# A change to a kernel

A Trainium2 kernel in raw Bass. Each change is traced through the code before it is run; then its result is given, and at the end why.

## The inputs

From the reference program:

~~~python
kernel_name = 'mk_decoder_postln_d1_seqx_r4_81aeb2'
~~~

The reference program's inputs, by name, type and shape:

~~~text
x: float32 [8, 112, 256]
ctx_1024: float32 [8, 375, 256]
mask_1x1xSxS2_ik0: int32 [1, 1, 112, 375]
L0_attn_w_qkv: float32 [256, 3072]
L0_attn_w_out: float32 [1024, 256]
L0_attn_b_out: float32 [256]
L0_xattn_Wq: float32 [256, 256]
L0_xattn_bq: float32 [256]
L0_xattn_Wk: float32 [256, 256]
L0_xattn_bk: float32 [256]
L0_xattn_Wv: float32 [256, 256]
L0_xattn_bv: float32 [256]
L0_xattn_Wo: float32 [256, 256]
L0_xattn_bo: float32 [256]
L0_ffn_up: float32 [8, 512, 256]
L0_ffn_gate: float32 [8, 512, 256]
L0_ffn_down: float32 [8, 256, 512]
L0_ffn_router: float32 [8, 256]
L0_ffn_w_up_s: float32 [512, 256]
L0_ffn_w_gate_s: float32 [512, 256]
L0_ffn_w_down_s: float32 [256, 512]
~~~

## The kernel

This version passes the check below. Parts that the changes do not touch are left out, as marked.

~~~python
from contextlib import ExitStack
import concourse.bass as bass
from concourse import mybir
dt = mybir.dt
F32, F32R, BF16, I32, U32 = dt.float32, dt.float32r, dt.bfloat16, dt.int32, dt.uint32
ALU = mybir.AluOpType
ACT = mybir.ActivationFunctionType
AX = mybir.AxisListType
B, S, C = 8, 112, 256
KC = C // 128
H = 16
D1 = 64
INNER = H * D1
G1 = 4
S2 = 375
KT = 3
SK = S2 // KT
D2 = C // H
VP = 32
E, HID = 8, 512
HT = HID // 128
T = B * S
TILE = 128
ROUTED_TILES = (T - E) // TILE + E
EPS = 1e-5
MASKED = 1e30
STRIPS = 4
GROUPS = H // STRIPS
SLOTS = B * GROUPS
RING = 2 * STRIPS
FEWEST_TILES = -(-T // TILE)
EXTRA_TILES = ROUTED_TILES - FEWEST_TILES
PAIRS = B // 2
NT = T // TILE
S_PAIR = 2 * S
WARM = 3
def build(nc, a, out):
    ctx = ExitStack()
    with ctx:
        def sb(name, shape, d=F32):
            return ctx.enter_context(nc.sbuf_tensor(name, shape, d))
        def sem(name):
            return ctx.enter_context(nc.semaphore(name))
        def sems(name, n):
            return [sem(f"{name}_{j}") for j in range(n)]
        bank = [ctx.enter_context(nc.psum_tensor(f"bank{j}", [128, 512], F32)) for j in range(8)]
        slots_x = nc.dram_tensor("slots_x", (ROUTED_TILES * TILE, C), F32, kind="Internal").ap()
        slots_s = nc.dram_tensor("slots_s", (ROUTED_TILES * TILE, C + 1), F32, kind="Internal").ap()
        ident = sb("ident", [128, 128])
        minus_half = sb("minus_half", [128, 1])
        xres = sb("xres", [128, NT, C])
        x2T = sb("x2T", [128, KC, T])
        wx = sb("wx", [128, 4, KC, C])
        cols = sb("cols", [128, 2, KC])
        rows = sb("rows", [128, 3, C])
        ybuf = sb("ybuf", [128, 2, C])
        stats = sb("stats", [128, 2, 6])
# ... lines 58 to 63 left out
        dns = sb("dns", [128, HT, C])
        blank = sb("blank", [128, C + 1])
        ids = sb("ids", [128, 2], U32)
        UG, DN = KC * 2 * HID, HT * C
        ARENA = E * (UG + DN)
        arena = sb("arena", [128, ARENA])
        top = [0]
        def carve(n):
            top[0] += n
            assert top[0] <= ARENA
            return arena[:, top[0] - n:top[0]]
# ... lines 75 to 77 left out
        v1 = [carve(INNER)[0:S] for _ in range(2)]
        qT = [carve(8 * S_PAIR).rearrange("p (k n) -> p k n", k=8) for _ in range(2)]
        kT = [carve(8 * S_PAIR).rearrange("p (k n) -> p k n", k=8) for _ in range(2)]
        oT1 = carve(8 * T).rearrange("p (k n) -> p k n", k=8)
        by_expert = arena[:, :].rearrange("p (e n) -> p e n", e=E)
        ug = by_expert[:, :, 0:UG].rearrange("p e (k n) -> p e k n", k=KC)
        dn = by_expert[:, :, UG:UG + DN].rearrange("p e (k n) -> p e k n", k=HT)
        nm1 = sb("nm1", [S, H])
        rs1 = sb("rs1", [S, H])
        rc1 = sb("rc1", [S, H])
        mid = sb("mid", [128, 1, 2 * KC * S2])
        ctxT = mid[:, 0, :].rearrange("p (b k n) -> p b k n", b=2, k=KC)
        kT2 = sb("kT2", [128, 2, KC, S2])
        qz = sb("qz", [128, 2, KC, 2, 2, S])
        v2_all = sb("v2", [128, 2 * KT * H * VP])
        v2 = v2_all[0:SK, :].rearrange("p (b k h d) -> p b k h d", b=2, k=KT, h=H)
        qscale = sb("qscale", [128, 2, S_PAIR])
        parity = sb("parity", [128, 2])
        x1T = sb("x1T", [128, KC, T])
        p2_all = sb("p2", [128, RING * S2])
        p2 = [p2_all[0:S, j * S2:(j + 1) * S2] for j in range(RING)]
        pT_all = sb("pT2", [128, RING * KT * S])
        pT2 = pT_all[:, :].rearrange("p (r t n) -> p r t n", r=RING, t=KT)
        nm2 = nm1[0:S, :]
        oT2 = sb("oT2", [128, 4, S])
        o2 = sb("o2", [S, C])
        rc2 = rc1[0:S, :]
        on2T = x1T
        mask_i = sb("mask_i", [S, S2], I32)
        mask0 = sb("mask0", [S, S2])
        allm = sb("allm", [S, 1])
        anym = sb("anym", [S, 1])
        anyw = oT2[0:S, :, :].rearrange("p k n -> p (k n)")[:, 0:128]
        bias = mask0
        p1 = [p2_all[0:S, j * G1 * S:(j + 1) * G1 * S].rearrange("p (k n) -> p k n", k=G1) for j in range(4)]
        pT1 = [pT_all[0:S, j * G1 * S:(j + 1) * G1 * S].rearrange("p (k n) -> p k n", k=G1) for j in range(4)]
        SH = 4 * TILE
# ... lines 115 to 143 left out
        hrT = spent[:, 2 * C:2 * C + HID].rearrange("p (k n) -> p k n", k=HT)
        gr = p2_all[:, 2 * C:2 * C + HID]
        zr = p2_all[:, 0:C]
        shared_r = p2_all[:, 4 * C:5 * C + 1]
        fin = [p2_all[:, j * C:(j + 1) * C] for j in (6, 7)]
        ysh = v2_all[:, 0:NT * (C + 1)].rearrange("p (b n) -> p b n", b=NT)
        mv3 = used[:, 640:642]
        st3 = used[:, 704:710]
# ... lines 152 to 159 left out
        zeroed = sem("zeroed")
        qk_pe, qk_sb, v1_pe, v1_sb = sem("qk_pe"), sem("qk_sb"), sem("v1_pe"), sem("v1_sb")
        scores1 = sems("scores1", 4)
        max1, norm1, turn1, pt1 = sem("max1"), sem("norm1"), sem("turn1"), sem("pt1")
        exp1 = sems("exp1", 4)
        rcp1 = sem("rcp1")
        pv1 = sems("pv1", 2)
        ot1 = sems("ot1", 2)
        wout1 = sem("wout1")
        xb1 = sem("xb1")
        y1, st1, ag1, ve1, rstd1, x1_done = (sem(n) for n in ("y1", "st1", "ag1", "ve1", "rstd1", "x1_done"))
        ctx_loaded = sems("ctx_loaded", 2)
        prep = sem("prep")
        q_any = sem("q_any")
        v2_ones = sem("v2_ones")
        xb2 = sem("xb2")
        x1t_pe, x1t_sb, q_pe, q_sb = (sem(n) for n in ("x1t_pe", "x1t_sb", "q_pe", "q_sb"))
        k_pe, k_sb, v_pe, v_sb = sem("k_pe"), sem("k_sb"), sem("v_pe"), sem("v_sb")
        scores2, max2, exp2, turn2 = sem("scores2"), sem("max2"), sem("exp2"), sem("turn2")
        pt2_act, pt2_dve = sem("pt2_act"), sem("pt2_dve")
        pv2 = sem("pv2")
        ot2 = sem("ot2")
        on_pe, rc_done, on_sb, ont_pe, ont_sb = (sem(n) for n in ("on_pe", "rc_done", "on_sb", "ont_pe", "ont_sb"))
        wo_pe = sem("wo_pe")
        y2, st2, ag2, ve2, rstd2, x2_done = (sem(n) for n in ("y2", "st2", "ag2", "ve2", "rstd2", "x2_done"))
        x2t_pe, x2t_sb = sem("x2t_pe"), sem("x2t_sb")
        lgt_sb = sem("lgt_sb")
        s_logit, s_route, s_incl, s_eload = sem("s_logit"), sem("s_route"), sem("s_incl"), sem("s_eload")
        sh_gu, sh_g, sh_h, sh_y, sh_ysb = (sem(n) for n in ("sh_gu", "sh_g", "sh_h", "sh_y", "sh_ysb"))
        scattered, tokens, shared_out = sem("scattered"), sem("tokens"), sem("shared_out")
        xs_loaded, shared_in = sem("xs_loaded"), sem("shared_in")
        xst_pe, xst_sb, gu_pe, g_sb, h_sb, ht_pe, ht_sb, yr_pe = (
            sem(n) for n in ("xst_pe", "xst_sb", "gu_pe", "g_sb", "h_sb", "ht_pe", "ht_sb", "yr_pe"))
        sum3, ids_sb, stats3, aggr3, ve3s, rstd3, done3, stored = (
            sem(n) for n in ("sum3", "ids_sb", "stats3", "aggr3", "ve3s", "rstd3", "done3", "stored"))
        PE_S1, PE_J1, PE_T1, PE_U1, PE_W1 = bank[0:2], bank[2:4], bank[4], bank[5:7], bank[7]
        PE_S2, PE_V2, PE_M2 = bank[0:STRIPS], bank[5], bank[6]
        PE_T2 = (bank[4], bank[7], PE_S2[0], PE_S2[1])
        PE_L2 = PE_S2[2]
        def head1(g, n):
            return 2 * G1 * (g // 2) + 2 * n + g % 2
        ROUTE_ONEHOT, ROUTE_SLOTS, ROUTE_EXPERTS = 4, 13 + NT, 19 + NT
        def routed_tiles(eng):
            eng.wait_ge(s_route, ROUTE_EXPERTS)
            return eng.value_load(extra_i[0:1, 0:1], min_val=0, max_val=EXTRA_TILES) + FEWEST_TILES
        def width(grp):
            return min(SH, T - grp * SH)
        block = ctx.enter_context(nc.Block())
        @block.sync
        def _(sp):
# ... lines 210 to 218 left out
            for j, n in enumerate(("b_out", "bv", "bo")):
                sp.dma_start(rows[:, j, :], a[n].to_broadcast([128, C])).then_inc(w_loaded["small"], 16)
            sp.dma_start(mask_i[:], a["mask"]).then_inc(w_loaded["mask"], 16)
            sp.dma_start(cols[:, 0, :], a["bq"]).then_inc(w_loaded["small"], 16)
            sp.dma_start(cols[:, 1, :], a["bk"]).then_inc(w_loaded["small"], 16)
            sp.dma_start(routerT[:], a["router"]).then_inc(w_loaded["small"], 16)
            for j, n in enumerate(("wq", "wk", "wv", "wo")):
                sp.dma_start(wx[:, j], a[n]).then_inc(w_loaded["small"], 16)
            for p in range(2):
                sp.dma_start(ctxT[:, p], a["ctxT"][p]).then_inc(ctx_loaded[p], 16)
            sp.dma_start(ugs[:], a["ug"][E]).then_inc(w_loaded["shared"], 16)
            sp.dma_start(dns[:], a["dn"][E]).then_inc(w_loaded["shared"], 16)
            sp.wait_ge(consts, 3)
            for t in range(ROUTED_TILES):
                sp.dma_start(slots_x[t * TILE:(t + 1) * TILE, :], blank[:, 0:C]).then_inc(zeroed, 16)
            for t in range(ROUTED_TILES):
                sp.dma_start(slots_s[t * TILE:(t + 1) * TILE, :], blank[:]).then_inc(zeroed, 16)
            def load_ctx(b):
                sp.wait_ge(v_pe, (b - 2) * KT + KT)
                sp.dma_start(ctxT[:, b % 2], a["ctxT"][b]).then_inc(ctx_loaded[b % 2], 16)
            load_ctx(2)
            sp.wait_ge(wout1, NT)
# ... lines 241 to 245 left out
            def load_tile(t):
                sp.dma_start(xs, slots_x[bass.ds(t * TILE, TILE), :]).then_inc(xs_loaded, 16)
            def load_shared(t):
                sp.dma_start(shared_r, slots_s[bass.ds(t * TILE, TILE), :]).then_inc(shared_in, 16)
# ... lines 250 to 267 left out
            sp.wait_ge(stored, tiles * 16)
            sp.sem_inc(pause, 1)
        @block.gpsimd
        def _(g):
            g.memset(ident[:], 0.0).then_inc(consts, 1)
            g.memset(minus_half[:], -0.5).then_inc(consts, 1)
            g.memset(blank[:, 0:C], 0.0)
            g.iota(blank[:, C:C + 1], pattern=[[0, 1]], base=1 << 20, channel_multiplier=1,
                   allow_small_or_imprecise_dtypes=True).then_inc(consts, 1)
            g.wait_ge(consts, 3)
            g.affine_select(out=ident[:], in_=ident[:], compare_op=ALU.not_equal, fill=1.0, base=0,
                            pattern=[[-1, 128]], channel_multiplier=1).then_inc(consts, 1)
            g.wait_ge(consts, 4)
            g.memset(ones[:], 1.0).then_inc(consts, 1)
            g.memset(v2_all[:], 0.0).then_inc(v2_ones, 1)
            g.wait_ge(v2_ones, 1)
            g.memset(v2[:, :, :, :, D2:D2 + 1], 1.0).then_inc(v2_ones, 1)
            g.wait_ge(consts, 5)
            g.iota(steps7[:], pattern=[[TILE, 7]], base=0, channel_multiplier=0,
                   allow_small_or_imprecise_dtypes=True).then_inc(consts, 1)
            g.iota(eidx[:], pattern=[[1, E]], base=0, channel_multiplier=0,
                   allow_small_or_imprecise_dtypes=True).then_inc(consts, 1)
            g.iota(tiles_i[:], pattern=[[1, ROUTED_TILES]], base=0, channel_multiplier=0,
                   allow_small_or_imprecise_dtypes=True).then_inc(consts, 1)
            g.wait_ge(w_loaded["x"], 16)
            g.wait_ge(w_loaded["small"], 16 * 10)
            def root(p, done):
                g.tensor_tensor(rstd[:, p:p + 1], veps[:, p:p + 1], minus_half[:], ALU.pow).then_inc(done, 1)
            for t in range(NT):
                if t >= 2:
                    g.wait_ge(y1, t - 1)
                g.tensor_tensor(xb[:, t % 2], xres[:, t], rows[:, 0], ALU.add).then_inc(xb1, 1)
                if t >= 1:
                    g.wait_ge(ve1, t)
# ... lines 302 to 304 left out
            def add_bo(t):
                g.wait_ge(x1_done, t + 1)
                if t < 2:
                    g.wait_ge(y1, NT)
                else:
                    g.wait_ge(y2, t - 1)
                g.tensor_tensor(xb[:, t % 2], xres[:, t], rows[:, 2], ALU.add).then_inc(xb2, 1)
            add_bo(0)
            add_bo(1)
# ... lines 314 to 327 left out
            g.iota(ysh[:, :, C:C + 1], pattern=[[TILE, NT]], base=0, channel_multiplier=1,
                   allow_small_or_imprecise_dtypes=True).then_inc(tokens, 1)
            g.wait_ge(tokens, 1)
            for b in range(NT):
# ... lines 332 to 335 left out
            def root3(t, p):
                g.wait_ge(ve3s, t + 1)
                g.tensor_tensor(rs3[:, p:p + 1], ve3[:, p:p + 1], minus_half[:], ALU.pow).then_inc(rstd3, 1)
            def to_out(t, p):
                g.wait_ge(done3, t + 1)
                g.sem_inc(pause, 1)
                g.indirect_dma_start(flat, bass.IndirectOffsetOnAxis(ids[:, p:p + 1], 0), fin[p], None,
                                     bounds_check=T - 1, oob_is_err=False).then_inc(stored, 16)
# ... lines 344 to 349 left out
        def _(pe):
            def project_qk(n):
                i, u = n // 8, n % 8
                if i == 0:
                    if n == 0:
                        pe.wait_ge(xT_loaded[0], 16)
                    if n > 0:
                        pe.wait_ge(w_qk[u], 16)
                elif n == 8:
                    pe.wait_ge(xT_loaded[1], 16)
                if n in (8, 9) or n >= 8 and u in (4, 5) or n >= 16 and u in (0, 1):
                    pe.wait_ge(v1_sb, 2 * (n // 4) - 2 + n % 2 + 1)
                elif n >= 2:
                    pe.wait_ge(qk_sb, n - 1)
                J = PE_J1[n % 2]
                for m in range(2):
                    if n == 0:
                        pe.wait_ge((w_first, w_qk[0])[m], 16)
                    for k in range(KC):
                        mm = pe.matmul(J[:, m * S_PAIR:(m + 1) * S_PAIR], wqk[:, 2 * u + m, k, :], xT[:, i, k, :],
                                       start=(k == 0), stop=(k == KC - 1))
                mm.then_inc(qk_pe, 1)
# ... lines 372 to 400 left out
            def turn(g, b):
                if b == 0:
                    pe.wait_ge(consts, 4)
                pe.wait_ge(norm1, b * 4 + (g + 1))
                if b * 4 + g >= 1:
                    pe.wait_ge(pt1, b * 4 + g)
                for n in range(G1):
                    mm = pe.transpose(PE_T1[0:S, n * S:(n + 1) * S], p1[g][:, n, :], ident[0:S, 0:S])
                mm.then_inc(turn1, 1)
            def value1(pair, b):
# ... lines 411 to 415 left out
                for n in range(G1):
                    for g in (2 * pair, 2 * pair + 1):
                        h = head1(g, n)
                        col = (h // 2 % 4) * S
                        mm = pe.matmul(PE_U1[pair][64 * (h % 2):64 * (h % 2) + 64, col:col + S],
                                       v1[b % 2][:, h * D1:(h + 1) * D1], pT1[g][:, n, :], start=True, stop=True)
                mm.then_inc(pv1[pair], 1)
            def out1(t):
                pe.wait_ge(ot1[1], t + 2)
                pe.wait_ge(ot1[0], t + 2)
                if t == 0:
                    pe.wait_ge(w_loaded["out"], 16)
                    pe.wait_ge(prep, 7)
                else:
                    pe.wait_ge(y1, t)
                for k in range(8):
                    mm = pe.matmul(PE_W1[:, 0:C], oT1[:, k, t * TILE:(t + 1) * TILE], wout[:, k, :], start=(k == 0), stop=(k == 7))
                mm.then_inc(wout1, 1)
            def turn_x1(t, M=PE_M2):
                pe.wait_ge(x1_done, t + 1)
                for k in range(KC):
                    mm = pe.transpose(M[:, k * TILE:(k + 1) * TILE], xres[:, t, k * 128:(k + 1) * 128], ident[:])
                mm.then_inc(x1t_pe, 1)
            def project_q(i, M=PE_M2):
                pe.wait_ge(x1t_sb, 5 if i == 1 else min(-(-(i + 1) * S_PAIR // TILE), NT))
                for m in range(KC):
                    for k in range(KC):
                        mm = pe.matmul(M[:, m * S_PAIR:(m + 1) * S_PAIR], wx[:, 0, k, m * 128:(m + 1) * 128],
                                       x1T[:, k, i * S_PAIR:(i + 1) * S_PAIR], start=(k == 0), stop=(k == KC - 1))
                mm.then_inc(q_pe, 1)
            def project_k(m, b, M=PE_M2):
                if m == 0:
                    pe.wait_ge(ctx_loaded[b % 2], (b // 2 + 1) * 16)
                for k in range(KC):
                    mm = pe.matmul(M[:, 0:S2], wx[:, 1, k, m * 128:(m + 1) * 128], ctxT[:, b % 2, k, :],
                                   start=(k == 0), stop=(k == KC - 1))
                mm.then_inc(k_pe, 1)
            def project_v(t, b, M=PE_M2):
                for k in range(KC):
                    mm = pe.matmul(M[0:SK, 0:C], ctxT[:, b % 2, k, t * SK:(t + 1) * SK], wx[:, 2, k, :],
                                   start=(k == 0), stop=(k == KC - 1))
                mm.then_inc(v_pe, 1)
            def between1(b, c):
                J = PE_J1[c % 2]
                if b < B - 1 and c < 2:
                    project_v1(b + 1, c)
                elif b < B - 2:
                    project_qk(8 + 4 * b + c - 2)
                elif b == B - 2:
                    if c == 2:
                        pe.wait_ge(w_loaded["small"], 16 * 10)
                    if c < 4:
                        pe.wait_ge(v1_sb, 2 * B - 3 + c)
                        project_k(c - 2, 0, J)
                    else:
                        pe.wait_ge(k_sb, c - 3)
                        project_v(c - 4, 0, J)
                elif c < 2:
                    pe.wait_ge(v_sb, c + 1)
                    turn_x1(c, J)
                elif c == 2:
                    pe.wait_ge(x1t_sb, 1)
                    project_v(2, 0, J)
                elif c == 3:
                    project_q(0, J)
                elif c == 4:
                    pe.wait_ge(v_sb, KT)
                    project_k(0, 1, J)
                else:
                    pe.wait_ge(q_sb, 1)
                    project_k(1, 1, J)
            pe.wait_ge(consts, 3)
            for _ in range(WARM):
                pe.matmul(PE_M2[:, 0:C], blank[:, 0:128], blank[:, 0:C], start=True, stop=True)
            for n in range(8):
                project_qk(n)
            for c in range(2):
                project_v1(0, c)
            for b in range(B):
                score1(0, b)
                if b >= 2:
                    out1(b - 2)
                between1(b, 0)
                if b < 2:
                    between1(b, 1)
                score1(1, b)
                if b >= 2:
                    between1(b, 1)
                turn(0, b)
# ... lines 505 to 513 left out
                if b == 1:
                    pe.wait_ge(prep, 5)
                    pe.matmul(PE_W1[:, 0:S], anyw, ident[0:S, 0:S], start=True, stop=True).then_inc(q_any, 1)
            def score2(n):
                b, g = n // GROUPS, n % GROUPS
# ... lines 519 to 523 left out
                else:
                    pe.wait_ge(max2, n * STRIPS)
                if g == 0:
                    pe.wait_ge(q_sb, b // 2 + 1)
                    pe.wait_ge(k_sb, (b + 1) * KC)
                m, par = g // 2, g % 2
                for r in range(STRIPS):
                    rows_r = slice(32 * r, 32 * r + 32)
                    mm = pe.matmul(PE_S2[r][0:S, 0:S2], qz[rows_r, b // 2 % 2, m, par, b % 2, :], kT2[rows_r, b % 2, m, :],
                                   start=True, stop=True)
                mm.then_inc(scores2, 1)
            def turn2_(n, r):
                pe.wait_ge(exp2, n * STRIPS + r + 1)
                if n == 0 and r == 0:
                    pe.wait_ge(pt1, 4 * B)
                elif n == 0 and r == 1:
                    pe.wait_ge(y1, NT)
                elif r == 0:
                    pe.wait_ge(pt2_act, n * 3 - 2)
                elif r == 1:
                    pe.wait_ge(pt2_act, n * 3 - 1)
                elif n + 1 < SLOTS:
                    pe.wait_ge(max2, (n + 1) * STRIPS + r - 1)
                i = n * STRIPS + r
                for t in range(KT):
                    mm = pe.transpose(PE_T2[r][0:SK, t * S:(t + 1) * S], p2[i % RING][:, t * SK:(t + 1) * SK], ident[0:S, 0:S])
                mm.then_inc(turn2, 1)
            def value2(n):
                b, g = n // GROUPS, n % GROUPS
                pe.wait_ge(pt2_act, n * 3 + 3)
                pe.wait_ge(pt2_dve, n + 1)
                if g == 0:
                    pe.wait_ge(v_sb, b * KT + KT)
                    if b == 0:
                        pe.wait_ge(ot1[0], B)
                    else:
                        pe.wait_ge(ot2, b)
                for t in range(KT):
                    for r in range(STRIPS):
                        mm = pe.matmul(PE_V2[VP * r:VP * r + VP, g * S:(g + 1) * S], v2[:, b % 2, t, g * STRIPS + r, :],
                                       pT2[0:SK, (n * STRIPS + r) % RING, t, :], start=(t == 0), stop=(t == KT - 1))
                mm.then_inc(pv2, 1)
            def turn_o(b, M=PE_M2):
                pe.wait_ge(ot2, b + 1)
                for n in range(4):
                    mm = pe.transpose(M[0:S, n * 128:(n + 1) * 128], oT2[:, n, :], ident[:])
                mm.then_inc(on_pe, 1)
            def turn_on(b, M=PE_M2):
                pe.wait_ge(on_sb, b + 1)
                for k in range(KC):
                    mm = pe.transpose(M[:, k * S:(k + 1) * S], o2[:, k * 128:(k + 1) * 128], ident[0:S, 0:S])
                mm.then_inc(ont_pe, 1)
            def out2(t):
                pe.wait_ge(ont_sb, t + 2)
                for k in range(KC):
                    mm = pe.matmul(PE_M2[:, 0:C], on2T[:, k, t * TILE:(t + 1) * TILE], wx[:, 3, k, :], start=(k == 0), stop=(k == KC - 1))
                mm.then_inc(wo_pe, 1)
            def turn_x2(t, M=PE_L2):
                pe.wait_ge(x2_done, t + 1)
                for k in range(KC):
                    mm = pe.transpose(M[:, k * TILE:(k + 1) * TILE], xres[:, t, k * 128:(k + 1) * 128], ident[:])
                mm.then_inc(x2t_pe, 1)
            def between_first(g, place):
# ... lines 587 to 604 left out
            def between(n, place):
                b, g = n // GROUPS, n % GROUPS
                if place == 1:
                    pe.wait_ge(max2, n * STRIPS + 3)
                if b == 0:
                    between_first(g, place)
# ... lines 611 to 644 left out
            def lent_banks_back(n):
                b, g = n // GROUPS, n % GROUPS
                if n >= 2:
                    pe.wait_ge(pt2_act, (n - 1) * 3)
                    pe.wait_ge(pt2_dve, n - 1)
                if g == 1 and b >= 1:
                    pe.wait_ge(v_sb, b * KT + KT)
                if g == 2 and b >= 3:
                    pe.wait_ge(x2t_sb, b - 2)
                if g == 3 and b + 1 < B:
                    pe.wait_ge(v_sb, (b + 1) * KT + 1)
                if g == 0 and b >= 1:
                    pe.wait_ge(v_sb, b * KT + 2)
            for n in range(SLOTS):
                score2(n)
# ... lines 660 to 676 left out
            def logits_first():
                pe.wait_ge(x2t_sb, NT - 1)
                for k in range(KC):
                    for j in range(STRIPS):
                        n = len(range(j, NT - 1, STRIPS))
                        tokens = x2T[:, k, :].rearrange("p (t n) -> p t n", n=TILE)[:, j:NT - 1:STRIPS, :]
                        mm = pe.matmul(bank[0][32 * j:32 * j + 32, 0:n * TILE].rearrange("p (t n) -> p t n", n=TILE), routerT[:, k, :], tokens,
                                       start=(k == 0), stop=(k == KC - 1))
                mm.then_inc(s_logit, 1)
            def logits_rest():
                pe.wait_ge(x2t_sb, NT)
                j = (NT - 1) % STRIPS
                for k in range(KC):
                    mm = pe.matmul(bank[7][32 * j:32 * j + 32, 0:TILE], routerT[:, k, :], x2T[:, k, (NT - 1) * TILE:T],
                                   start=(k == 0), stop=(k == KC - 1))
                mm.then_inc(s_logit, 1)
            def turn_logits(half):
                pe.wait_ge(lgt_sb, half + 1)
                n = 32 * min(STRIPS, NT - half * STRIPS)
                mm = pe.transpose(bank[6][:, half * 128:half * 128 + n], lgT[0:n, half * TILE:(half + 1) * TILE], ident[0:n, 0:n])
                if half:
                    mm.then_inc(s_logit, 1)
            def shared(n, part, ks=range(KC)):
                if part == 0 and n >= 2 and ks[0] == 0:
                    pe.wait_ge(sh_h, n - 1)
                grp, m = n // HT, n % HT
                for k in ks:
                    mm = pe.matmul(bank[2 + 2 * (n % 2) + part][:, 0:width(grp)], ugs[:, k, part * HID + m * 128:part * HID + (m + 1) * 128],
                                   x2T[:, k, grp * SH:grp * SH + width(grp)], start=(k == 0), stop=(k == KC - 1))
                if k == KC - 1:
                    mm.then_inc(sh_gu, 1)
            def shared_down(grp):
                pe.wait_ge(sh_h, (grp + 1) * HT)
                for n in range(width(grp) // TILE):
                    t = grp * 4 + n
                    if t >= 2:
                        pe.wait_ge(sh_ysb, t - 1)
                    for m in range(HT):
                        mm = pe.matmul(bank[6 + t % 2][:, 0:C], hTs[:, m, n * TILE:(n + 1) * TILE], dns[:, m, :],
                                       start=(m == 0), stop=(m == HT - 1))
                    mm.then_inc(sh_y, 1)
# ... lines 718 to 739 left out
            pe.matmul(bank[1][:, NT * E:2 * NT * E], ones[:], onehot.rearrange("p b e -> p (b e)"),
                      start=True, stop=True).then_inc(s_incl, 1)
            shared(2, 1, range(1, 2))
            for n in (3, 4):
# ... lines 744 to 750 left out
            XB, GB, UB, HB, YB = bank[0], bank[2], bank[4], bank[1], bank[6]
            def head_tile(t, first):
                pe.wait_ge(xs_loaded, t * 16 + 16)
                if not first:
                    pe.wait_ge(xst_sb, t)
                for k in range(KC):
                    mm = pe.transpose(XB[:, k * 128:(k + 1) * 128], xs[:, k * 128:(k + 1) * 128], ident[:])
                mm.then_inc(xst_pe, 1)
            def gate(t, e, first):
                pe.wait_ge(xst_sb, t + 1)
                if not first:
                    pe.wait_ge(g_sb, t)
                for k in range(KC):
                    mm = pe.matmul(GB[:, :], xsT[:, k, :], arena[:, bass.ds(e[k], HID)], start=(k == 0), stop=(k == KC - 1))
                mm.then_inc(gu_pe, 1)
            def up(t, e):
                for k in range(KC):
                    mm = pe.matmul(UB[:, :], xsT[:, k, :], arena[:, bass.ds(e[KC + k], HID)], start=(k == 0), stop=(k == KC - 1))
                mm.then_inc(gu_pe, 1)
            def turn_h(t, first):
                pe.wait_ge(h_sb, t + 1)
                if not first:
                    pe.wait_ge(ht_sb, t)
                for m in range(HT):
                    mm = pe.transpose(HB[:, m * 128:(m + 1) * 128], hr[:, m * 128:(m + 1) * 128], ident[:])
                mm.then_inc(ht_pe, 1)
            def down(t, e, first):
                pe.wait_ge(ht_sb, t + 1)
                if first:
                    pe.wait_ge(sh_ysb, NT)
                else:
                    pe.wait_ge(sum3, t)
                for m in range(HT):
                    mm = pe.matmul(YB[:, 0:C], hrT[:, m, :], arena[:, bass.ds(e[m], C)], start=(m == 0), stop=(m == HT - 1))
                mm.then_inc(yr_pe, 1)
            def of_expert(t, offsets):
                e = pe.value_load(expert[0:1, bass.ds(t, 1)], min_val=0, max_val=E - 1)
                return [pe.snap(e * (UG + DN) + o) for o in offsets]
            def gates_ups(t):
                return of_expert(t, [part * HID + k * 2 * HID for part in range(2) for k in range(KC)])
            def downs(t):
                return of_expert(t, [UG + m * C for m in range(HT)])
            head_tile(0, True)
            e = gates_ups(0)
            shared(7, 0)
            shared(7, 1)
            pe.wait_ge(w_experts, 32 * E)
            pe.wait_ge(sh_h, 7)
            gate(0, e, True)
            shared_down(1)
            up(0, e)
            head_tile(1, False)
            def step(t, first, last):
                e = gates_ups(t + 1)
                gate(t + 1, e, False)
                d = downs(t)
                turn_h(t, first)
                up(t + 1, e)
                if not last:
                    head_tile(t + 2, False)
                down(t, d, first)
            step(0, True, False)
            with pe.Fori(1, tiles - 2) as t:
                step(t, False, False)
            step(tiles - 2, False, True)
            d = downs(tiles - 1)
            turn_h(tiles - 1, False)
            down(tiles - 1, d, False)
        @block.scalar
        def _(act):
            def evac_v(c, b):
                act.wait_ge(v1_pe, 2 * b + c + 1)
                if b >= 2:
                    act.wait_ge(pv1[1], b - 1)
                act.activation(v1[b % 2][:, 512 * c:512 * (c + 1)], PE_J1[c][0:S, :], ACT.Copy).then_inc(v1_sb, 1)
            def exps(g, b):
                act.wait_ge(max1, b * 4 + (g + 1))
                if b >= 1:
                    act.wait_ge(turn1, b * 4 + (g - 3))
                for n in range(G1):
                    h = G1 * g + n
                    e = act.activation(p1[g][:, n, :], PE_S1[g % 2][0:S, n * S:(n + 1) * S], ACT.Exp,
                                       bias=nm1[:, h:h + 1], accum_out=rs1[:, h:h + 1])
                e.then_inc(exp1[g], 1)
            def evac_o(half, b):
                act.wait_ge(pv1[half], b + 1)
                act.activation(oT1[:, 4 * half:4 * half + 4, b * S:(b + 1) * S],
                               PE_U1[half][:, 0:4 * S].rearrange("p (k n) -> p k n", k=4), ACT.Copy).then_inc(ot1[half], 1)
            def evac_k(m, b, J=PE_M2):
                act.wait_ge(k_pe, b * KC + (m + 1))
                act.activation(kT2[:, b % 2, m, :], J[:, 0:S2], ACT.Identity, bias=cols[:, 1, m:m + 1]).then_inc(k_sb, 1)
            def evac_x1(t, M=PE_M2):
                act.wait_ge(x1t_pe, t + 1)
                act.activation(x1T[:, :, t * TILE:(t + 1) * TILE], M[:, 0:KC * TILE].rearrange("p (k n) -> p k n", k=KC),
                               ACT.Copy).then_inc(x1t_sb, 1)
            def evac_on(b):
                act.wait_ge(ont_pe, b + 1)
                act.activation(on2T[:, :, b * S:(b + 1) * S], PE_M2[:, 0:KC * S].rearrange("p (k n) -> p k n", k=KC),
                               ACT.Copy).then_inc(ont_sb, 1)
            def evac_x2(t, M=PE_L2):
                act.wait_ge(x2t_pe, t + 1)
                act.activation(x2T[:, :, t * TILE:(t + 1) * TILE], M[:, 0:KC * TILE].rearrange("p (k n) -> p k n", k=KC),
                               ACT.Copy).then_inc(x2t_sb, 1)
# ... lines 854 to 871 left out
                        evac_k(m, 0, PE_J1[m])
                evac_o(0, b)
                if b == B - 1:
                    evac_k(0, 1, PE_J1[0])
                    evac_k(1, 1, PE_J1[1])
                evac_o(1, b)
            def exps2(n, r):
                i = n * STRIPS + r
                act.wait_ge(max2, i + 1)
                act.activation(p2[i % RING], p2[i % RING], ACT.Exp, bias=nm2[:, i % H:i % H + 1], scale=-1.0).then_inc(exp2, 1)
            def evac_pt(n, r):
                i = n * STRIPS + r
                act.wait_ge(turn2, i + 1)
                if n >= 2:
                    act.wait_ge(pv2, n - 1)
                act.activation(pT2[0:SK, i % RING], PE_T2[r][0:SK, 0:KT * S].rearrange("p (k n) -> p k n", k=KT),
                               ACT.Copy).then_inc(pt2_act, 1)
            def before_exps(n):
                b, g = n // GROUPS, n % GROUPS
                if b == 0 and g >= 2:
                    evac_x1(g + 2)
                if g == 1 and 1 <= b < B - 1:
                    evac_k(0, b + 1)
            def between(n, place):
                b, g = n // GROUPS, n % GROUPS
                if (g, place) == (0, 1) and b == 0:
                    evac_x1(2)
                if (g, place) == (1, 0) and b == 0:
                    evac_x1(3)
                if (g, place) == (1, 0) and 1 <= b < B - 1:
                    evac_k(1, b + 1)
# ... lines 903 to 926 left out
            def evac_logits():
                act.wait_ge(s_logit, 1)
                act.activation(lgT[:, 0:TILE], bank[0][:, 0:TILE], ACT.Copy)
                n = 32 * ((NT - 1) % STRIPS)
                act.activation(lgT[0:n, TILE:2 * TILE], bank[0][0:n, TILE:2 * TILE], ACT.Copy).then_inc(lgt_sb, 1)
            def shared_silu(n):
                act.wait_ge(sh_gu, 2 * n + 1)
                if n >= 1:
                    act.wait_ge(sh_h, n)
                act.activation(gs[:, 0:width(n // HT)], bank[2 + 2 * (n % 2)][:, 0:width(n // HT)], ACT.Silu).then_inc(sh_g, 1)
            evac_logits()
            evac_on(B - 1)
            shared_silu(0)
            evac_x2(NT - 1, bank[1])
            for n in range(1, 2 * HT):
                shared_silu(n)
            def tile_silu(t, first):
                act.wait_ge(gu_pe, t * 2 + 1)
                if not first:
                    act.wait_ge(h_sb, t)
                act.activation(gr[:], bank[2][:], ACT.Silu).then_inc(g_sb, 1)
            def evac_h(t, first):
                act.wait_ge(ht_pe, t + 1)
                if not first:
                    act.wait_ge(yr_pe, t)
                act.activation(hrT, bank[1][:].rearrange("p (k n) -> p k n", k=HT), ACT.Copy).then_inc(ht_sb, 1)
            tiles = routed_tiles(act)
            tile_silu(0, True)
# ... lines 955 to 961 left out
        def _(v):
            def evac_qk(n):
                i, u = n // 8, n % 8
                v.wait_ge(qk_pe, n + 1)
                if i >= 2:
                    v.wait_ge(scores1[3], 2 * i - 2)
                dst = (qT if u < 4 else kT)[i % 2][:, 2 * (u % 4):2 * (u % 4) + 2, :]
                v.tensor_scalar(dst, PE_J1[n % 2][:, 0:2 * S_PAIR].rearrange("p (k n) -> p k n", k=2),
                                D1 ** -0.5 if u < 4 else 1.0, None, ALU.mult).then_inc(qk_sb, 1)
            def rowmax(g, b):
                v.wait_ge(scores1[g], b + 1)
                if b >= 1:
                    v.wait_ge(exp1[g], b)
                v.tensor_reduce(nm1[:, G1 * g:G1 * g + G1], PE_S1[g % 2][0:S, 0:G1 * S].rearrange("p (k n) -> p k n", k=G1),
                                AX.X, ALU.max, negate=True).then_inc(max1, 1)
            def normalise(g, b):
                c = slice(G1 * g, G1 * g + G1)
                v.wait_ge(exp1[g], b + 1)
                v.reciprocal(rc1[:, c], rs1[:, c]).then_inc(rcp1, 1)
                v.wait_ge(rcp1, b * 4 + (g + 1))
                v.tensor_tensor(p1[g], p1[g], rc1[:, c].unsqueeze(2).to_broadcast([S, G1, S]), ALU.mult).then_inc(norm1, 1)
            def evac_pt(g, b):
                v.wait_ge(turn1, b * 4 + (g + 1))
                if b >= 1:
                    v.wait_ge(pv1[g // 2], b)
                v.tensor_copy(pT1[g], PE_T1[0:S, 0:G1 * S].rearrange("p (k n) -> p k n", k=G1)).then_inc(pt1, 1)
            def layernorm_a(src, done, added, b, p, sy, ss, sa, sv):
                v.wait_ge(done, b + 1)
                v.wait_ge(added, b + 1)
                v.tensor_tensor(ybuf[:, p], src, xb[:, p], ALU.add).then_inc(sy, 1)
                v.wait_ge(sy, b + 1)
                v.bn_stats(stats[:, p], ybuf[:, p]).then_inc(ss, 1)
                v.wait_ge(ss, b + 1)
                v.sem_inc(pause, 1)
                v.bn_aggr(mv[:, p], stats[:, p]).then_inc(sa, 1)
                v.wait_ge(sa, b + 1)
                v.tensor_scalar(veps[:, p:p + 1], mv[:, p, 1:2], EPS, None, ALU.add).then_inc(sv, 1)
            def ln1_a(t):
                layernorm_a(PE_W1[:, 0:C], wout1, xb1, t, t % 2, y1, st1, ag1, ve1)
            def ln1_b(t):
                p = t % 2
                v.wait_ge(rstd1, t + 1)
                v.tensor_scalar(xres[:, t], ybuf[:, p], mv[:, p, 0:1], rstd[:, p:p + 1], ALU.subtract, ALU.mult).then_inc(x1_done, 1)
            def mask_bias():
                v.wait_ge(w_loaded["mask"], 16)
                v.tensor_scalar(mask0[:], mask_i[:], 0.0, None, ALU.is_equal).then_inc(prep, 1)
                v.wait_ge(prep, 1)
                v.tensor_reduce(allm[:], mask0[:], AX.X, ALU.min).then_inc(prep, 1)
                v.wait_ge(prep, 2)
                v.tensor_scalar(anym[:], allm[:], -1.0, 1.0, ALU.mult, ALU.add).then_inc(prep, 1)
                v.wait_ge(prep, 3)
                v.wait_ge(consts, 5)
                v.tensor_scalar(anyw, ones[0:S, :], anym[:], None, ALU.mult).then_inc(prep, 1)
                v.tensor_scalar(bias[:], mask0[:], anym[:], MASKED, ALU.mult, ALU.mult).then_inc(prep, 1)
            def query_scale():
                v.wait_ge(q_any, 1)
                v.wait_ge(consts, 4)
                v.tensor_reduce(parity[:], ident[:].rearrange("p (a two d) -> p two a d", two=2, d=D2), AX.XY, ALU.add).then_inc(prep, 1)
                v.wait_ge(prep, 6)
                for par in range(2):
                    last = v.tensor_scalar(qscale[:, par].rearrange("p (j n) -> p j n", j=2),
                                           PE_W1[:, 0:S].unsqueeze(1).to_broadcast([128, 2, S]),
                                           parity[:, par:par + 1], -D2 ** -0.5, ALU.mult, ALU.mult)
                last.then_inc(prep, 1)
            def evac_q(i, M=PE_M2):
                v.wait_ge(q_pe, i + 1)
                if i == 0:
                    v.wait_ge(prep, 7)
                if i >= 2:
                    v.wait_ge(scores2, (2 * i - 2) * GROUPS)
                for m in range(KC):
                    last = v.scalar_tensor_tensor(out=qz[:, i % 2, m].rearrange("p a j n -> p a (j n)"),
                                                  in0=M[:, m * S_PAIR:(m + 1) * S_PAIR].unsqueeze(1).to_broadcast([128, 2, S_PAIR]),
                                                  scalar=cols[:, 0, m:m + 1], in1=qscale[:], op0=ALU.add, op1=ALU.mult)
                last.then_inc(q_sb, 1)
            def evac_v(t, b, M=PE_M2):
                v.wait_ge(v_pe, b * KT + (t + 1))
                v.tensor_tensor(v2[:, b % 2, t, :, 0:D2], M[0:SK, 0:C].rearrange("p (h d) -> p h d", h=H),
                                rows[0:SK, 1, :].rearrange("p (h d) -> p h d", h=H), ALU.add).then_inc(v_sb, 1)
            for n in range(8):
                evac_qk(n)
            for b in range(B):
                rowmax(0, b)
                rowmax(1, b)
                normalise(0, b)
                if b >= 2:
                    ln1_a(b - 2)
                rowmax(2, b)
                normalise(1, b)
                if b == B - 1:
                    evac_pt(0, b)
                rowmax(3, b)
                if b < B - 1:
                    evac_pt(0, b)
# ... lines 1056 to 1081 left out
                if b == 1:
                    query_scale()
            def mask_and_max(n, r):
                i = n * STRIPS + r
                v.wait_ge(scores2, n + 1)
                if i >= RING:
                    v.wait_ge(turn2, i - RING + 1)
                v.sem_inc(pause, 1)
                v.tensor_tensor_reduce(p2[i % RING], PE_S2[r][0:S, 0:S2], bias[:], 1.0, 3e38, ALU.add, ALU.min,
                                       accum_out=nm2[:, i % H:i % H + 1]).then_inc(max2, 1)
            def evac_pt2(n):
                i = n * STRIPS + STRIPS - 1
                v.wait_ge(turn2, i + 1)
                if n >= 2:
                    v.wait_ge(pv2, n - 1)
                v.tensor_copy(pT2[0:SK, i % RING], PE_T2[STRIPS - 1][0:SK, 0:KT * S].rearrange("p (k n) -> p k n", k=KT)).then_inc(pt2_dve, 1)
            def evac_ot(b):
                v.wait_ge(pv2, GROUPS * (b + 1))
                if b >= 1:
                    v.wait_ge(on_pe, b)
                v.tensor_copy(oT2[:], PE_V2[:, 0:4 * S].rearrange("p (k n) -> p k n", k=4)).then_inc(ot2, 1)
            def normalise2(b, M=PE_M2):
                o = M[0:S, :].rearrange("p (h d) -> p h d", h=H)
                v.wait_ge(on_pe, b + 1)
                v.reciprocal(rc2[:].unsqueeze(2), o[:, :, D2:D2 + 1]).then_inc(rc_done, 1)
                v.wait_ge(rc_done, b + 1)
                v.tensor_tensor(o2[:].rearrange("p (h d) -> p h d", h=H), o[:, :, 0:D2],
                                rc2[:].unsqueeze(2).to_broadcast([S, H, D2]), ALU.mult).then_inc(on_sb, 1)
            def ln2_a(t):
                layernorm_a(PE_M2[:, 0:C], wo_pe, xb2, t, t % 2, y2, st2, ag2, ve2)
            def ln2_b(t):
                p = t % 2
                v.wait_ge(rstd2, t + 1)
                v.tensor_scalar(xres[:, t], ybuf[:, p], mv[:, p, 0:1], rstd[:, p:p + 1], ALU.subtract, ALU.mult).then_inc(x2_done, 1)
# ... lines 1116 to 1158 left out
            def shared_product(k):
                v.wait_ge(sh_g, k + 1)
                v.wait_ge(sh_gu, 2 * k + 2)
                v.tensor_tensor(hTs[:, k % HT, 0:width(k // HT)], gs[:, 0:width(k // HT)], bank[3 + 2 * (k % 2)][:, 0:width(k // HT)], ALU.mult).then_inc(sh_h, 1)
            n = [0]
            def chain(ins):
                n[0] += 1
                ins.then_inc(s_route, 1)
                v.wait_ge(s_route, n[0])
            shared_product(0)
            v.wait_ge(s_logit, 2)
            rest = slice(32 * ((NT - 1) % STRIPS), 32 * ((NT - 1) % STRIPS) + 32)
            v.tensor_copy(lgT[rest, TILE:2 * TILE], bank[7][rest, 0:TILE]).then_inc(lgt_sb, 1)
            v.wait_ge(s_logit, 3)
            chain(v.tensor_copy(logit, bank[6][:, 0:NT * 32].rearrange("p (b e) -> p b e", b=NT)[:, :, 0:E]))
# ... lines 1174 to 1194 left out
            for e in range(E):
                if e == 0:
                    v.tensor_copy(ends[:, 1:2], ntile[:, 0:1]).then_inc(s_eload, 1)
                else:
                    v.wait_ge(s_eload, e)
                    v.tensor_tensor(ends[:, e + 1:e + 2], ends[:, e:e + 1], ntile[:, e:e + 1], ALU.add).then_inc(s_eload, 1)
            v.wait_ge(s_eload, E)
            shared_product(3)
# ... lines 1203 to 1217 left out
            def shared_sum(b):
                v.wait_ge(sh_y, b + 1)
                v.tensor_tensor(ysh[:, b, 0:C], bank[6 + b % 2][:, 0:C], xres[:, b], ALU.add).then_inc(sh_ysb, 1)
            v.wait_ge(x2_done, NT)
            for b in range(4):
                shared_sum(b)
            for k in range(4, 7):
                if k == 4:
                    v.wait_ge(sh_y, 4)
                shared_product(k)
            def evac_x(t, first):
                v.wait_ge(xst_pe, t + 1)
                if not first:
                    v.wait_ge(gu_pe, t * 2)
                v.tensor_copy(xsT, bank[0][:, 0:KC * 128].rearrange("p (k n) -> p k n", k=KC)).then_inc(xst_sb, 1)
            def product(t, first):
                v.wait_ge(g_sb, t + 1)
                v.wait_ge(gu_pe, t * 2 + 2)
                if not first:
                    v.wait_ge(ht_pe, t)
                v.tensor_tensor(hr[:], gr[:], bank[4][:], ALU.mult).then_inc(h_sb, 1)
            def finish(t, first, p=0):
                v.wait_ge(yr_pe, t + 1)
                v.wait_ge(shared_in, t * 16 + 16)
                if not first:
                    v.wait_ge(done3, t)
                v.tensor_tensor(zr, bank[6][:, 0:C], shared_r[:, 0:C], ALU.add).then_inc(sum3, 1)
                if not first and p == 0:
                    v.wait_ge(stored, t * 16)
# ... lines 1247 to 1252 left out
                v.wait_ge(aggr3, t + 1)
                v.tensor_scalar(ve3[:, p:p + 1], mv3[:, 1:2], EPS, None, ALU.add).then_inc(ve3s, 1)
                v.wait_ge(rstd3, t + 1)
                v.tensor_scalar(fin[p], zr, mv3[:, 0:1], rs3[:, p:p + 1], ALU.subtract, ALU.mult).then_inc(done3, 1)
# ... lines 1257 to 1273 left out
def kernel(**inputs):
# ... lines 1275 to 1278 left out
    def tiles(w):
        return np.ascontiguousarray(w.reshape(-1, 128, w.shape[1]).transpose(1, 0, 2))
    def split(w, n):
        return np.ascontiguousarray(w.reshape(KC, 128, n, -1).transpose(1, 2, 0, 3))
    def per_batch(x):
        return np.ascontiguousarray(x.transpose(0, 2, 1).reshape(B, KC, 128, -1).transpose(0, 2, 1, 3))
    def by_group(w, axis):
        split = w.shape[:axis] + (2, STRIPS, 2, D2) + w.shape[axis + 1:]
        return np.ascontiguousarray(np.swapaxes(w.reshape(split), axis + 1, axis + 2).reshape(w.shape))
# ... lines 1288 to 1312 left out
    aps = {n: nc.dram_tensor("in_" + n, v.shape, dt.from_np(v.dtype), kind="ExternalInput").ap() for n, v in arrays.items()}
    out = nc.dram_tensor("out_x", (B, S, C), F32, kind="ExternalOutput").ap()
# ... lines 1315 to 1318 left out
~~~

## The check

Each version is built for the chip and then run in the instruction-level simulator with its race detector on. The run must end, and the outputs must be finite and agree with the reference within bounds. A version can fail by a data race, a semaphore race, a deadlock, NaN or inf, wrong values, a read of memory that it has not written, or a refusal by the build. The simulator fills memory that was never written with NaN and refuses most reads of bytes that still belong to an earlier tile. The race detector takes semaphore waits and drains, with what follows from them, as order. Queue order serves between TensorE's matmuls and transposes, except in the row-tile case below; on another engine it does not order a compute instruction's write after an earlier compute instruction's read, whatever the distance. It also counts as data races, when nothing orders them, two engines on one PSUM bank and 32-partition quadrant, reads included; two matmuls from different row tiles of one tiling mode into one bank and quadrant; and two Pool instructions in which different Q7 cores both read or both write the same 16 partitions, the cores being counted from each operand's start partition. A wait on an engine's compute instruction covers its earlier compute instructions. Most reads of SBUF or PSUM bytes last written under another tensor's name are refused, padding included.

## Change 1, to the kernel above

~~~diff
--- before.py
+++ after.py
@@ -14,7 +14,8 @@
 G1 = 4
 S2 = 375
 KT = 3
-SK = S2 // KT
+SP = S2 + S2 % 2
+KEYS = [(128 * t, min(128 * t + 128, S2)) for t in range(KT)]
 D2 = C // H
 VP = 32
 E, HID = 8, 512
@@ -33,7 +34,6 @@
 PAIRS = B // 2
 NT = T // TILE
 S_PAIR = 2 * S
-WARM = 3
 def build(nc, a, out):
     ctx = ExitStack()
     with ctx:
@@ -90,12 +90,13 @@
         kT2 = sb("kT2", [128, 2, KC, S2])
         qz = sb("qz", [128, 2, KC, 2, 2, S])
         v2_all = sb("v2", [128, 2 * KT * H * VP])
-        v2 = v2_all[0:SK, :].rearrange("p (b k h d) -> p b k h d", b=2, k=KT, h=H)
+        v2 = v2_all[:, :].rearrange("p (b k h d) -> p b k h d", b=2, k=KT, h=H)
         qscale = sb("qscale", [128, 2, S_PAIR])
         parity = sb("parity", [128, 2])
         x1T = sb("x1T", [128, KC, T])
-        p2_all = sb("p2", [128, RING * S2])
-        p2 = [p2_all[0:S, j * S2:(j + 1) * S2] for j in range(RING)]
+        p2_all = sb("p2", [128, RING * SP])
+        p2_rows = p2_all[0:S, :].rearrange("p (r n) -> p r n", r=RING)
+        p2 = [p2_rows[:, j, 0:S2] for j in range(RING)]
         pT_all = sb("pT2", [128, RING * KT * S])
         pT2 = pT_all[:, :].rearrange("p (r t n) -> p r t n", r=RING, t=KT)
         nm2 = nm1[0:S, :]
@@ -172,6 +173,7 @@
         prep = sem("prep")
         q_any = sem("q_any")
         v2_ones = sem("v2_ones")
+        p2_padded = sem("p2_padded")
         xb2 = sem("xb2")
         x1t_pe, x1t_sb, q_pe, q_sb = (sem(n) for n in ("x1t_pe", "x1t_sb", "q_pe", "q_sb"))
         k_pe, k_sb, v_pe, v_sb = sem("k_pe"), sem("k_sb"), sem("v_pe"), sem("v_sb")
@@ -280,6 +282,7 @@
             g.wait_ge(consts, 4)
             g.memset(ones[:], 1.0).then_inc(consts, 1)
             g.memset(v2_all[:], 0.0).then_inc(v2_ones, 1)
+            g.memset(p2_rows[:, :, S2:SP], 0.0).then_inc(p2_padded, 1)
             g.wait_ge(v2_ones, 1)
             g.memset(v2[:, :, :, :, D2:D2 + 1], 1.0).then_inc(v2_ones, 1)
             g.wait_ge(consts, 5)
@@ -451,8 +454,9 @@
                                    start=(k == 0), stop=(k == KC - 1))
                 mm.then_inc(k_pe, 1)
             def project_v(t, b, M=PE_M2):
+                k0, k1 = KEYS[t]
                 for k in range(KC):
-                    mm = pe.matmul(M[0:SK, 0:C], ctxT[:, b % 2, k, t * SK:(t + 1) * SK], wx[:, 2, k, :],
+                    mm = pe.matmul(M[0:k1 - k0, 0:C], ctxT[:, b % 2, k, k0:k1], wx[:, 2, k, :],
                                    start=(k == 0), stop=(k == KC - 1))
                 mm.then_inc(v_pe, 1)
             def between1(b, c):
@@ -485,8 +489,8 @@
                     pe.wait_ge(q_sb, 1)
                     project_k(1, 1, J)
             pe.wait_ge(consts, 3)
-            for _ in range(WARM):
-                pe.matmul(PE_M2[:, 0:C], blank[:, 0:128], blank[:, 0:C], start=True, stop=True)
+            for j, first in ((4, 128), (7, 80), (0, 128), (1, 80)):
+                pe.matmul(bank[j][:, first:first + C], blank[:, 0:128], blank[:, 0:C], start=True, stop=True)
             for n in range(8):
                 project_qk(n)
             for c in range(2):
@@ -546,7 +550,8 @@
                     pe.wait_ge(max2, (n + 1) * STRIPS + r - 1)
                 i = n * STRIPS + r
                 for t in range(KT):
-                    mm = pe.transpose(PE_T2[r][0:SK, t * S:(t + 1) * S], p2[i % RING][:, t * SK:(t + 1) * SK], ident[0:S, 0:S])
+                    k0, k1 = KEYS[t][0], min(KEYS[t][0] + 128, SP)
+                    mm = pe.transpose(PE_T2[r][0:k1 - k0, t * S:(t + 1) * S], p2_rows[:, i % RING, k0:k1], ident[0:S, 0:S])
                 mm.then_inc(turn2, 1)
             def value2(n):
                 b, g = n // GROUPS, n % GROUPS
@@ -559,9 +564,10 @@
                     else:
                         pe.wait_ge(ot2, b)
                 for t in range(KT):
+                    n_keys = KEYS[t][1] - KEYS[t][0]
                     for r in range(STRIPS):
-                        mm = pe.matmul(PE_V2[VP * r:VP * r + VP, g * S:(g + 1) * S], v2[:, b % 2, t, g * STRIPS + r, :],
-                                       pT2[0:SK, (n * STRIPS + r) % RING, t, :], start=(t == 0), stop=(t == KT - 1))
+                        mm = pe.matmul(PE_V2[VP * r:VP * r + VP, g * S:(g + 1) * S], v2[0:n_keys, b % 2, t, g * STRIPS + r, :],
+                                       pT2[0:n_keys, (n * STRIPS + r) % RING, t, :], start=(t == 0), stop=(t == KT - 1))
                 mm.then_inc(pv2, 1)
             def turn_o(b, M=PE_M2):
                 pe.wait_ge(ot2, b + 1)
@@ -884,7 +890,7 @@
                 act.wait_ge(turn2, i + 1)
                 if n >= 2:
                     act.wait_ge(pv2, n - 1)
-                act.activation(pT2[0:SK, i % RING], PE_T2[r][0:SK, 0:KT * S].rearrange("p (k n) -> p k n", k=KT),
+                act.activation(pT2[:, i % RING], PE_T2[r][:, 0:KT * S].rearrange("p (k n) -> p k n", k=KT),
                                ACT.Copy).then_inc(pt2_act, 1)
             def before_exps(n):
                 b, g = n // GROUPS, n % GROUPS
@@ -1035,9 +1041,10 @@
                                                   scalar=cols[:, 0, m:m + 1], in1=qscale[:], op0=ALU.add, op1=ALU.mult)
                 last.then_inc(q_sb, 1)
             def evac_v(t, b, M=PE_M2):
+                n_keys = KEYS[t][1] - KEYS[t][0]
                 v.wait_ge(v_pe, b * KT + (t + 1))
-                v.tensor_tensor(v2[:, b % 2, t, :, 0:D2], M[0:SK, 0:C].rearrange("p (h d) -> p h d", h=H),
-                                rows[0:SK, 1, :].rearrange("p (h d) -> p h d", h=H), ALU.add).then_inc(v_sb, 1)
+                v.tensor_tensor(v2[0:n_keys, b % 2, t, :, 0:D2], M[0:n_keys, 0:C].rearrange("p (h d) -> p h d", h=H),
+                                rows[0:n_keys, 1, :].rearrange("p (h d) -> p h d", h=H), ALU.add).then_inc(v_sb, 1)
             for n in range(8):
                 evac_qk(n)
             for b in range(B):
@@ -1094,7 +1101,7 @@
                 v.wait_ge(turn2, i + 1)
                 if n >= 2:
                     v.wait_ge(pv2, n - 1)
-                v.tensor_copy(pT2[0:SK, i % RING], PE_T2[STRIPS - 1][0:SK, 0:KT * S].rearrange("p (k n) -> p k n", k=KT)).then_inc(pt2_dve, 1)
+                v.tensor_copy(pT2[:, i % RING], PE_T2[STRIPS - 1][:, 0:KT * S].rearrange("p (k n) -> p k n", k=KT)).then_inc(pt2_dve, 1)
             def evac_ot(b):
                 v.wait_ge(pv2, GROUPS * (b + 1))
                 if b >= 1:
~~~

### Trace

1. The hunks, in order.
   - Constants: `SK` goes. `SP = 376`, and `KEYS` = (0,128), (128,256), (256,375). `WARM` goes.
   - `v2` spans 128 partitions.
   - `p2_all` grows from 3000 to 3008 columns, with `p2_rows` as rows of 376 and `p2` as their first 375 columns.
   - A new semaphore `p2_padded`.
   - A new Pool memset of `p2_rows[:, :, 375:376]`, placed between the two `v2` memsets.
   - `project_v` writes 128, 128 and 119 output partitions.
   - The warm matmuls move from bank 6 to banks 4, 7, 0 and 1.
   - `turn2_` transposes 128, 128 and 120 columns.
   - `value2` contracts 128, 128 and 119 keys.
   - The ScalarE and VectorE copies into `pT2` take all 128 partitions.
   - VectorE `evac_v` takes 128, 128 and 119 partitions.

2. Key ranges. The three pieces cover 0 to 374 once, 375 keys in all. For t=2, `project_v` reads `ctxT[..., 256:375]` (inside S2) and writes 119 partitions. `evac_v` reads the same 119, and `value2` uses `v2[0:119]` with `pT2[0:119]`. The padded key sits at partition 119 of piece 2 and is never contracted. Values agree with the earlier 3 x 125 split, since softmax times V sums over keys in any grouping. The ones column exists on all 128 partitions, because the memset of `v2[..., D2:D2+1]` uses the new full view. The denominator therefore counts exactly the 375 keys.

3. Do the full 128-partition reads of `PE_T2[r][:, 0:336]` meet unwritten PSUM? For t=0 and t=1 the transposes write partitions 0 to 127 at columns 0:224. For t=2 they write 0 to 119 at columns 224:336, which leaves partitions 120 to 127. The warm matmuls write all 128 partitions of bank 4 at 128:384, bank 7 at 80:336, bank 0 at 128:384 and bank 1 at 80:336. Each range contains 224:336. The sources are `blank[:, 0:128]` and `blank[:, 0:C]`, both zero, after `pe.wait_ge(consts, 3)`; the iota that brings the third increment follows the blank memset. The remainder is finite and written under the same bank names. Closed.

4. Do the warm matmuls conflict with the first users of those banks? The first ScalarE or VectorE reads of banks 0 and 1 follow score matmuls through `scores1`. Bank 4 is first read after `turn1`, and bank 7 after `q_any` or `wout1`. Each of those increments comes from a later PE instruction, and the Trainium skill's TensorE page says matmuls complete in program order. Each output is 256 fp32 columns inside one bank (128+256=384, 80+256=336). Each has `start=True`, and every printed later user of these banks starts its own group, so no stale written bit matters. Closed.

5. Operand rules. The transposes contract 112 partitions with `ident[0:112, 0:112]` and give 128 or 120 output partitions, both at most 128. They fit one bank (336 columns). The `value2` output strips start at 0, 32, 64 and 96 with 32 columns of weights, unchanged. The `pT2` copies write [128, 3, 112], which matches their input. Row counts of 128, 128 and 119 start at partition 0 and span the four row groups, as 125 did. `p2` costs 32 more bytes per partition, which is negligible. Legal.

6. Who writes each pad column before `turn2_` reads it? Pads are at columns 375, 751, 1127, 1503, 1879, 2255, 2631 and 3007. The four `p1` views take `p2_all[0:S, j*448:(j+1)*448]`, that is 0:1792. `p1[0]` covers column 375, `p1[1]` covers 751, `p1[2]` covers 1127 and `p1[3]` covers 1503. The first four pads then hold attention-1 probabilities, finite and never contracted. The last four come only from the memset. By the first `turn2_` the PE has passed `pe.wait_ge(y1, t)` in `out1`. `y1` follows `xb1`, which Pool increments long after the memset. The reads are therefore ordered and the values are harmless.

7. The overlap with `p1` raises a second question: is the memset ordered against the first `p1` writes? The Pool sequence is: consts 1, 2, 3 (ident, minus_half, blank iota), consts 4 (affine_select), `g.memset(ones[:], 1.0).then_inc(consts, 1)` giving 5, the `v2_all` memset giving v2_ones 1, then `g.memset(p2_rows[:, :, S2:SP], 0.0).then_inc(p2_padded, 1)`. After it come v2_ones 2 and consts 6, 7, 8. In this kernel a consumer is ordered after the memset only by a wait, its own or one passed on through other engines' increments, on p2_padded 1, v2_ones 2, consts 6 or more, or later Pool increments such as `xb1`.

8. The first writer is `exps(0, 0)` on ScalarE: `act.activation(p1[g][:, n, :], ...)`. With g=0 and n=3 it covers columns 336:448 on partitions 0:112, which includes 375. Its printed wait is `act.wait_ge(max1, 1)`; the turn1 wait applies only for b >= 1. `max1` comes from `rowmax(0, 0)`, which waits `scores1[0]` at 1. That comes from `score1(0, 0)`, fed by `qk_sb`. The `evac_qk` instructions wait `qk_pe`, and `project_qk` waits on weight and input loads plus `consts` 3 at the head of the PE block. None of these increments comes from Pool after the memset. The `score1` lines are partly left out, and so are ScalarE lines 854 to 871. No diff hunk puts a wait on `p2_padded` anywhere, hidden places included, because every changed line is in the diff.

9. Do other printed waits help? `turn` waits consts 4 and `mask_bias` waits consts 5; both are reached before the memset. The first printed `xb1` consumer, `ln1_a`, runs at b=2. In b=0, `exps(1..3, 0)` and VectorE `normalise(g, 0)` for g = 1 to 3, which reads and writes `p1`, meet the same memset, at columns 751, 1127 and 1503. The memset is likely early in simulated time, since the loads take longer, but the check wants order rather than timing. The overlap is a write after write between Pool and ScalarE on SBUF with no semaphore path.

10. The other new Pool placement: the memset sits beside the `v2_all` memset on a different tensor. Both operands start at partition 0, so the Q7 cores touch their own partitions. The second `v2` memset still waits `v2_ones` 1. No new fault there.

11. `pT2` now writes partitions 125 to 127 too. `pT1` uses 0:112 of the same tensor. `evac_pt` waits `turn2`, whose PE instructions follow the attention-1 `value1` matmuls in order. Reuse from n >= 2 waits `pv2` at n-1. The same waits cover the extra partitions. Closed.

12. Weighing. Numerics, shapes and PSUM coverage hold. The fault is the pad memset: `p2_padded` is incremented and never waited on, while `exps(0, 0)` writes column 375 of the same tensor with no printed dependence on Pool past consts 3. Only an unseen, pre-existing wait on a later Pool increment could order them. The forecast is a data race reported on `p2` between the Pool memset and the first attention's exponentials.

Verdict before the run: it fails with a data race (chance of passing: 14 in 100).

### Result

The version failed with a data race.

~~~text
RaceCondition: Single-core race (core 0)
WRITE(p2) without proper synchronization with prior op WRITE(p2) which is Pool instruction #13, but this WRITE is only synchronized with Pool instructions through #9.
Prior Instruction I-223 :  PL Memset out=[dt.float32@p2_set+375:[[3008, 112], [376, 8]]] mode=Const constant=0  update:S[p2_padded]++1
Current Instruction I-3412 : ACT Activation out=[dt.float32@p2_set+336:[[3008, 112], [1, 112]], dt.float32@rs1_set+3:[[16, 112], [1, 1]]] in=[dt.float32@bank0_set+336:[[512, 112], [1, 112]], dt.float32@nm1_set+3:[[16, 112], [1, 1]], 1, 0] func=ActivationFunctionType.Exp  update:S[exp1_0]++1
~~~

## Trying a fix

Steps 6 to 8 found this fault. Pool I-223 is the memset from `p2_set+375`, eight columns 376 apart. ScalarE I-3412 writes from 336 for 112 columns, synchronized with Pool only through #9, not #13. ScalarE must wait for `p2_padded` before its first `p1` write.

~~~diff
--- before.py
+++ after.py
@@ -831,4 +831,6 @@
                 act.activation(v1[b % 2][:, 512 * c:512 * (c + 1)], PE_J1[c][0:S, :], ACT.Copy).then_inc(v1_sb, 1)
             def exps(g, b):
+                if b == 0:
+                    act.wait_ge(p2_padded, 1)
                 act.wait_ge(max1, b * 4 + (g + 1))
                 if b >= 1:
~~~

Every first-batch exponential now follows the pad memset. `normalise` follows through `exp1`, and the transposes that read the pads follow through `exp2`. Pool reaches the memset after `consts` 4, needing nothing from ScalarE, so no cycle appears, and the count is never passed by a second increment. What remains is a fault that the race hid, in the 128-partition copies or in left-out users of the widened tensor. The traced coverage makes that unlikely. Chance of passing: 88 in 100.

The patched version passed the check.

The pass confirms that ordering ScalarE after the pad memset removes the race; the patched version was not run on a chip. The patch cures the fault and gives up no part of the change. The wait stands in all four `exps` calls of batch 0; the first supplies the order and the other three add none. Placing the pad memset before the blank `iota` on Pool, whose `consts` increment PE awaits, would be another place to mend.

## Why change 1 failed

The deciding rule comes from the check: semaphore waits and drains, with what follows from them, order two engines, and an increment that nothing waits on orders nothing. Before the change no pad memset existed, so these `p1` writes had nothing on Pool to follow.

On a chip the missing order is the same: the Trainium skill's architecture page calls unsynced concurrent access a real hazard. A late memset would zero one probability in each row of a `p1` view. The input loads probably make that rare; not run.

The trace in hindsight. Step 8 decided it, with the column overlap from step 6 and the Pool sequence in step 7. Steps 8 and 12 left open whether the omitted `score1` and ScalarE lines held a wait on a later Pool increment; the message settles that they did not for this pair. The patched version keeps every changed line, so its pass agrees with steps 2 to 5, 10 and 11 on values, PSUM coverage and operands as far as the check goes. Step 9's remark that the memset is likely early in time was a guess, and the verdict did not rest on it.

To carry over. When a change adds an initialising memset on another engine to a buffer that has earlier aliased views, work out which accesses through any alias touch those columns, and check that each is ordered against the memset by semaphore waits or drains, directly or through what follows from them, not just that the later intended reader is ordered.
